# A change to a kernel

A Trainium2 kernel in raw Bass. Each change is traced through the code before it is run; then its result is given, and at the end why.

## The inputs

The reference program's inputs, by name, type and shape:

~~~text
x: float32 [2, 1024, 256]
ctx_512: float32 [2, 64, 128]
g_xattn: float32 [2]
g_ffn: float32 [2]
L0_xattn_ln1_g: float32 [256]
L0_xattn_ln1_b: float32 [256]
L0_xattn_ln2_g: float32 [256]
L0_xattn_ln2_b: float32 [256]
L0_xattn_a1_wq: float32 [16, 256, 32]
L0_xattn_a1_wk: float32 [16, 256, 32]
L0_xattn_a1_wv: float32 [16, 256, 32]
L0_xattn_a1_li1_w: float32 [512, 256]
L0_xattn_a1_li1_b: float32 [256]
L0_xattn_a1_lnx_g: float32 [256]
L0_xattn_a1_lnx_b: float32 [256]
L0_xattn_a1_lny_g: float32 [256]
L0_xattn_a1_lny_b: float32 [256]
L0_xattn_a1_ln3_g: float32 [256]
L0_xattn_a1_ln3_b: float32 [256]
L0_xattn_a1_li2_w: float32 [256, 1024]
L0_xattn_a1_li2_b: float32 [1024]
L0_xattn_a1_li3_w: float32 [1024, 256]
L0_xattn_a1_li3_b: float32 [256]
L0_xattn_a2_wq: float32 [16, 256, 32]
L0_xattn_a2_wk: float32 [16, 128, 32]
L0_xattn_a2_wv: float32 [16, 128, 32]
L0_xattn_a2_li1_w: float32 [512, 256]
L0_xattn_a2_li1_b: float32 [256]
L0_xattn_a2_lnx_g: float32 [256]
L0_xattn_a2_lnx_b: float32 [256]
L0_xattn_a2_lny_g: float32 [128]
L0_xattn_a2_lny_b: float32 [128]
L0_xattn_a2_ln3_g: float32 [256]
L0_xattn_a2_ln3_b: float32 [256]
L0_xattn_a2_li2_w: float32 [256, 1024]
L0_xattn_a2_li2_b: float32 [1024]
L0_xattn_a2_li3_w: float32 [1024, 256]
L0_xattn_a2_li3_b: float32 [256]
L0_ffn_wqkv: float32 [2, 256, 1536]
L0_ffn_q_scale: float32 [2, 64]
L0_ffn_k_scale: float32 [2, 64]
L0_ffn_wo: float32 [2, 512, 256]
L0_ffn_ln_g: float32 [2, 256]
L0_ffn_ln_b: float32 [2, 256]
L0_ffn_w1: float32 [2, 256, 1364]
L0_ffn_b1: float32 [2, 1364]
L0_ffn_w2: float32 [2, 682, 256]
L0_ffn_b2: float32 [2, 256]
L1_xattn_Wq: float32 [256, 256]
L1_xattn_bq: float32 [256]
L1_xattn_Wk: float32 [128, 256]
L1_xattn_bk: float32 [256]
L1_xattn_Wv: float32 [128, 256]
L1_xattn_bv: float32 [256]
L1_xattn_Wo: float32 [256, 256]
L1_xattn_bo: float32 [256]
L1_ffn_norm_weight: float32 [256]
L1_ffn_router_weight: float32 [16, 256]
L1_ffn_router_bias: float32 [16]
L1_ffn_fc1_weight: float32 [16, 1024, 256]
L1_ffn_fc1_bias: float32 [16, 1024]
L1_ffn_fc2_weight: float32 [16, 256, 1024]
L1_ffn_fc2_bias: float32 [16, 256]
~~~

## The kernel

This version passes the check below. Parts that the changes do not touch are left out, as marked.

~~~python
def build(nc, io, out):
    import concourse.bass as bass
    from concourse import mybir
    from collections import namedtuple
    from contextlib import ExitStack
    F32, F16, BF16, U32, I32 = mybir.dt.float32, mybir.dt.float16, mybir.dt.bfloat16, mybir.dt.uint32, mybir.dt.int32
    ALU = mybir.AluOpType
    ACT = mybir.ActivationFunctionType
    X = mybir.AxisListType.X
    P = 128
    B, N, D = io["x"].shape
    TOK = B * N
    NT = TOK // P
    TPB = N // P
    J = 4
    G = NT // J
    GW = J * P
# ... lines 18 to 30 left out
    def sb(name, shape, dt=F32, where=None):
        return (where or stack).enter_context(nc.sbuf_tensor(name, shape, dt))
    def ps(name, shape, where, dt=F32):
        return where.enter_context(nc.psum_tensor(name, shape, dt))
# ... lines 35 to 38 left out
    with stack:
        xres = sb("xres", [P, NT, D])
        x0res = sb("x0res", [P, NT, D])
        ident = sb("ident", [P, P])
# ... lines 43 to 46 left out
        HD = H1 * D1
        MC = HD // P
# ... lines 49 to 57 left out
        def tail_weights(phase, name, c, width=P):
# ... lines 59 to 85 left out
        CT, CD = io["ctx_512"].shape[1:]
# ... lines 87 to 132 left out
        with ExitStack() as c:
# ... lines 134 to 159 left out
            with nc.Block() as block:
# ... lines 161 to 297 left out
                def _(act):
# ... lines 299 to 308 left out
                    def affine(g):
# ... lines 310 to 312 left out
                        for k in range(KD):
                            act.activation(xTs[g % 2][:, k, :], zps[k][:], ACT.Identity, bias=aff[:, 1, k:k + 1],
                                           scale=aff[:, 0, k:k + 1]).then_inc(s.affine_done, 1)
                        for k in range(KD):
                            act.activation(yTs[g % 2][:, k, :], zps[k][:], ACT.Identity, bias=aff[:, 3, k:k + 1],
                                           scale=aff[:, 2, k:k + 1]).then_inc(s.affine_done, 1)
                    def high_part(g, n):
# ... lines 320 to 323 left out
                        act.activation(parts[:, t, 0, m, :], pps[n % 6][:], ACT.Copy,
                                       scale=SCALE1 if t == 0 else 1.0).then_inc(s.hi_done, 1)
# ... lines 326 to 390 left out
        with ExitStack() as c:
            QUAD = 4
            QUADS = B * H1 // QUAD
            UNITS = QUADS * TPB * QUAD
            prob = sb("prob", [P, 3, N], F32, c)
            probT = sb("probT", [P, 6, N], F32, c)
            after = sb("after", [P, P], F32, c)
            negmax = sb("negmax", [P, 4], F32, c)
            rowsum = sb("rowsum", [P, 2, QUAD], F32, c)
            rinv = sb("rinv", [P, 2, QUAD], F32, c)
# ... lines 401 to 403 left out
            def place(n):
# ... lines 405 to 407 left out
            def evac_parts(n):
                j, total = place(n)[2], blocks(n)
                if total <= 4:
                    return [("act" if j % 2 else "dve", 0, total)]
                low, high = ("dve", "act") if total == TPB else ("act", "dve")
# ... lines 413 to 420 left out
            with nc.Block() as block:
# ... lines 422 to 430 left out
                def _(pe):
                    def score(n):
                        quad, i, j = place(n)
                        buf = quad % 2 * QUAD + j
# ... lines 435 to 448 left out
                    def turn(n):
                        i, total = place(n)[1], blocks(n)
# ... lines 451 to 455 left out
                    def weigh(tile):
                        last = tile * QUAD + QUAD - 1
                        quad, i, _ = place(last)
                        total = blocks(last)
                        acc = slots[home(tile)]
                        for who, sem in (("act", s.evac_act), ("dve", s.evac_dve)):
                            if evacuated(who, last):
                                pe.wait_ge(sem, evacuated(who, last))
                        for at in range(total):
                            t = i + 1 + at if at < total - 1 else i
                            if t == i:
                                pe.wait_ge(s.masked, last + 1)
                            for j in range(QUAD):
                                mm = pe.matmul(acc[j * D1:(j + 1) * D1, 512:512 + P], vres[:, quad * QUAD + j, t, :],
                                               probT[:, (tile * QUAD + j) % 6, at * P:(at + 1) * P],
                                               start=(at == 0), stop=(at == total - 1))
                        mm.then_inc(s.pv_done, 1)
                        pe.wait_ge(s.widened, tile + 1)
                        pe.transpose(acc[:, 512 + P:512 + 2 * P], rwide[:, tile % 2, :, :].rearrange("p h d -> p (h d)"),
                                     ident[:]).then_inc(s.r_turned, 1)
# ... lines 476 to 485 left out
                def _(dve):
# ... lines 487 to 491 left out
                    def evacuate(n):
                        for who, lo, hi in evac_parts(n):
                            if who == "dve":
                                dve.wait_ge(s.turned, n + 1)
                                if n >= 6:
                                    dve.wait_ge(s.pv_done, (n - 6) // QUAD + 1)
                                dve.tensor_copy(probT[:, n % 6, lo * P:hi * P], slots[n % 4][:, lo * P:hi * P]).then_inc(s.evac_dve, 1)
# ... lines 499 to 521 left out
                def _(act):
# ... lines 523 to 531 left out
                    def evacuate(n):
                        for who, lo, hi in evac_parts(n):
                            if who == "act":
                                act.wait_ge(s.turned, n + 1)
                                if n >= 6:
                                    act.wait_ge(s.pv_done, (n - 6) // QUAD + 1)
                                act.copy(probT[:, n % 6, lo * P:hi * P], slots[n % 4][:, lo * P:hi * P]).then_inc(s.evac_act, 1)
# ... lines 539 to 552 left out
                def _(pool):
# ... lines 554 to 558 left out
                    for n in range(UNITS):
                        tile, total = n // QUAD, blocks(n)
# ... lines 561 to 574 left out
        def attention_tail(phase, weights, out_T, finish):
# ... lines 576 to 578 left out
            with ExitStack() as c:
# ... lines 580 to 593 left out
                tps = [ps(f"{phase}tps{i}", [P, GW], c) for i in range(4)]
# ... lines 595 to 598 left out
                with nc.Block() as block:
                    @block.gpsimd
                    def _(pool):
# ... lines 602 to 613 left out
                        def sums(g):
# ... lines 615 to 617 left out
                            for j in range(J):
                                pool.tensor_tensor(x1c[:, j, :], x1[:, j, :], x0res[:, g * J + j, :], ALU.add).then_inc(s.sum1, 1)
                            for j in range(J):
                                pool.wait_ge(s.sum1, g * J + j + 1)
                                pool.tensor_tensor(x1c[:, j, :], x1c[:, j, :], b3[:], ALU.add).then_inc(s.sum2, 1)
                        def inverse2(g, q):
                            two = slice(2 * q, 2 * q + 2)
                            pool.wait_ge(s.moments2, g * J + 2 * q + 2)
                            pool.tensor_scalar(var[:, 1, two], mom2[:, two, 1], EPS, None, ALU.add).then_inc(s.var2, 1)
# ... lines 627 to 644 left out
                    def _(dve):
                        def hidden_input(g):
# ... lines 647 to 650 left out
                            for q in range(2):
                                dve.wait_ge(s.p1_done, g * J + 2 * q + 2)
                                dve.tensor_tensor(x1[:, 2 * q:2 * q + 2, :], p1[q][:], xb[:, 2 * q:2 * q + 2, :],
                                                  ALU.add).then_inc(s.x1_done, 1)
# ... lines 655 to 666 left out
                        def result(g):
# ... lines 668 to 670 left out
                            for q in range(2):
                                two = range(2 * q, 2 * q + 2)
                                dve.wait_ge(s.p3_done, g * J + 2 * q + 2)
                                dve.tensor_tensor(y[:, 2 * q:2 * q + 2, :], p3[q][:], x1c[:, 2 * q:2 * q + 2, :],
                                                  ALU.add).then_inc(s.y_done, 1)
                                dve.wait_ge(s.y_done, g * 2 + q + 1)
                                if finish == "gate":
                                    for j in two:
                                        t = g * J + j
                                        dve.scalar_tensor_tensor(out=xres[:, t, :], in0=y[:, j, :], scalar=gate[:, 0:1],
                                                                 in1=xres[:, t, :], op0=ALU.mult, op1=ALU.add).then_inc(s.gated, 1)
# ... lines 682 to 696 left out
                                for j in two:
                                    t = g * J + j
                                    if finish == "norm":
                                        dve.wait_ge(s.scaled, g * J + j + 1)
                                        dve.scalar_tensor_tensor(out=x0res[:, t, :], in0=y[:, j, :], scalar=rs2[:, j:j + 1], in1=nb[:],
                                                                 op0=ALU.mult, op1=ALU.add).then_inc(s.x_out, 1)
# ... lines 703 to 712 left out
                    def _(act):
                        for g in range(G):
                            if g > 0:
                                act.wait_ge(s.h_done, g * FC)
                            for k in range(KD):
                                act.wait_ge(s.z_turned, g * KD + k + 1)
                                act.activation(zT[:, k, :], tps[k][:], ACT.Identity, bias=aff[:, 1, k:k + 1],
                                               scale=aff[:, 0, k:k + 1]).then_inc(s.zT_done, 1)
# ... lines 721 to 727 left out
                    def _(pe):
# ... lines 729 to 736 left out
                        def turn_z(g):
# ... lines 738 to 740 left out
                            for k in range(KD):
                                for j in range(J):
                                    mm = pe.transpose(tps[k][:, j * P:(j + 1) * P], z[:, j, k * P:(k + 1) * P], ident[:])
                                mm.then_inc(s.z_turned, 1)
                        def hidden(g):
                            pe.wait_ge(s.zT_done, g * KD + KD)
                            for f in range(FC):
                                if g * FC + f >= 2:
                                    pe.wait_ge(s.gelu_done, g * FC + f - 1)
                                for k in range(KD):
                                    mm = pe.matmul(tps[2 + f % 2][:], w2[:, k, f * P:(f + 1) * P], zT[:, k, :],
# ... lines 752 to 774 left out
        attention_tail("t1", t1_weights, lambda t, m: ores[:, t // TPB * MC + m, t % TPB * P:(t % TPB + 1) * P], "norm")
        t1ctx.close()
        def cross_attention(phase, H, DK, src, res, weights, affine, biases, scale, ahead):
            W = H * DK
            MC = W // P
            HQ = P // DK
            NW = HQ * CT
            NP2 = H // 2
            WIDE = 2 * DK
            NC = P // WIDE
            LEAD_X, LEAD_Q, LEAD_S = 10, 6, 2
            y, wq, wk, wv, aff, yaff, bq, bk, bv = weights
            with ExitStack() as c:
                yst = sb(phase + "yst", [P, 6], F32, c)
                ymo = sb(phase + "ymo", [P, 2], F32, c)
                yvar = sb(phase + "yvar", [P, 1], F32, c)
                yrs = sb(phase + "yrs", [P, 1], F32, c)
                yn = sb(phase + "yn", [P, CD], F32, c)
                yT = sb(phase + "yT", [P, P], F32, c)
# ... lines 794 to 800 stand in the diff
                vblk = sb(phase + "vblk", [P, B, NP2, 2, DK], F32, c)
                AHEAD = 4
                xst = sb(phase + "xst", [P, AHEAD, 6], F32, c)
                xmo = sb(phase + "xmo", [P, AHEAD, 2], F32, c)
                xvar = sb(phase + "xvar", [P, AHEAD], F32, c)
                xrs = sb(phase + "xrs", [P, AHEAD], F32, c)
                z = sb(phase + "z", [P, 2, D], F32, c)
# ... lines 808 to 825 stand in the diff
                    return n // J * MC + n % J
# ... lines 827 to 832 stand in the diff
                        sp.wait_ge(s.next_in, ahead(sp, s.next_in))
                    @block.gpsimd
                    def _(pool):
                        pool.memset(hmask[:], 1.0).then_inc(s.filled, 1)
                        pool.memset(vmask[:], 1.0).then_inc(s.filled, 1)
                        pool.wait_ge(s.filled, 2)
                        def inverse_deviation(t):
                            pool.wait_ge(s.x_moments, t + 1)
                            r = t % AHEAD
                            pool.tensor_scalar(xvar[:, r:r + 1], xmo[:, r, 1:2], EPS, None, ALU.add).then_inc(s.x_var, 1)
                            pool.wait_ge(s.x_var, t + 1)
                            if t >= AHEAD:
                                pool.wait_ge(s.z_done, t - AHEAD + 1)
                            pool.tensor_tensor(xrs[:, r:r + 1], xvar[:, r:r + 1], power[:, 0:1], ALU.pow).then_inc(s.x_rstd, 1)
                        inverse_deviation(0)
                        if affine:
                            pool.wait_ge(s.y_moments, 1)
                            pool.tensor_scalar(yvar[:], ymo[:, 1:2], EPS, None, ALU.add).then_inc(s.y_var, 1)
                            pool.wait_ge(s.y_var, 1)
                            pool.tensor_tensor(yrs[:], yvar[:], power[:, 0:1], ALU.pow).then_inc(s.y_rstd, 1)
                        for t in range(1, 4):
                            inverse_deviation(t)
                        for mask, width, n in ((hmask, DK, HQ), (vmask, CT, 2)):
                            pool.affine_select(out=mask[:], in_=mask[:], compare_op=ALU.is_ge, fill=0.0, base=0,
                                               pattern=[[-width, n]], channel_multiplier=1).then_inc(s.cut, 1)
                        pool.wait_ge(s.cut, 2)
                        for mask, width, n in ((hmask, DK, HQ), (vmask, CT, 2)):
# ... lines 860 to 866 stand in the diff
                        for b in range(B):
                            pool.tensor_tensor(vblk[:, b, :, :, :],
# ... lines 869 to 876 stand in the diff
                            dve.bn_stats(yst[:], y[:]).then_inc(s.y_stats, 1)
                            dve.wait_ge(s.y_stats, 1)
                            dve.bn_aggr(ymo[:], yst[:]).then_inc(s.y_moments, 1)
                        def y_apply():
                            dve.wait_ge(s.y_rstd, 1)
                            dve.tensor_scalar(yn[:], y[:], ymo[:, 0:1], yrs[:, 0:1], ALU.subtract, ALU.mult).then_inc(s.y_done, 1)
                        def duplicate():
                            dve.wait_ge(s.yT_done, 1)
                            dve.tensor_copy(ydup[:], yT[:].rearrange("p (b t) -> p b t", b=B).unsqueeze(2)
# ... lines 886 to 892 stand in the diff
                                    dve.tensor_copy(v[:, b, :], bank[:, 0:W]).then_inc(s.v_done, 1)
                            dve.wait_ge(s.masks_done, 2)
                            dve.wait_ge(s.kT_done, MC)
                            for b in range(B):
                                for m in range(MC):
                                    dve.tensor_tensor(kblk[:, b, m, :, :],
                                                      kT[:, m, b * CT:(b + 1) * CT].unsqueeze(1).to_broadcast([P, HQ, CT]),
                                                      hmask[:].unsqueeze(2).to_broadcast([P, HQ, CT]), ALU.mult).then_inc(s.k_built, 1)
                        def statistics(t):
                            r = t % AHEAD
# ... lines 903 to 905 left out
                        def normalise(t):
                            dve.wait_ge(s.x_rstd, t + 1)
                            if t >= 2:
                                dve.wait_ge(s.z_turned, t - 1)
# ... lines 910 to 939 stand in the diff
                                normalise(it + LEAD_X + 1)
                            if live(it + LEAD_X + AHEAD):
                                statistics(it + LEAD_X + AHEAD)
                            if it == START + 1 and affine:
                                y_apply()
                            if it == -LEAD_X + 1:
                                duplicate()
                            if it == -LEAD_X + 5:
                                blocks()
                    @block.scalar
                    def _(act):
                        def y_out():
                            act.wait_ge(s.y_turned, 1)
                            if affine:
                                act.activation(yT[:], sps[0][:, 0:P], ACT.Identity, bias=yaff[:, 1:2],
                                               scale=yaff[:, 0:1]).then_inc(s.yT_done, 1)
                            else:
                                act.copy(yT[:], sps[0][:, 0:P]).then_inc(s.yT_done, 1)
                        def keys():
                            act.wait_ge(s.kv_made, 1)
                            for m in range(MC):
                                if biases:
                                    act.activation(kT[:, m, :], sps[1][:, m * P:(m + 1) * P], ACT.Identity,
# ... lines 963 to 978 stand in the diff
                            if g >= 2:
                                act.wait_ge(s.q_done, (g - 1) * MC)
                            if affine:
                                for k in range(KD):
                                    ins = act.activation(xT[:, g % 2, k, j * P:(j + 1) * P], zps[:, k * P:(k + 1) * P], ACT.Identity,
                                                         bias=aff[:, 1, k:k + 1], scale=aff[:, 0, k:k + 1])
                                ins.then_inc(s.xT_done, 1)
                            else:
                                act.copy(xT[:, g % 2, :, j * P:(j + 1) * P],
                                         zps[:].rearrange("p (k t) -> p k t", k=KD)).then_inc(s.xT_done, 1)
                        def queries(n):
# ... lines 990 to 992 left out
                                act.wait_ge(s.scores, J * (g - 1))
                            if biases:
                                act.activation(qT[:, g % 2, m, :], qps[:], ACT.Identity, bias=bq[:, m:m + 1]).then_inc(s.qT_done, 1)
# ... lines 996 to 1010 stand in the diff
                    def _(pe):
                        def turn_y():
                            if affine:
                                pe.wait_ge(s.y_done, 1)
                            pe.transpose(sps[0][:, 0:P], yn[:] if affine else y[:], ident[:]).then_inc(s.y_turned, 1)
                        def keys_values():
# ... lines 1017 to 1032 stand in the diff
                                pe.wait_ge(s.xT_done, t)
                            for k in range(KD):
                                mm = pe.transpose(zps[:, k * P:(k + 1) * P], z[:, t % 2, k * P:(k + 1) * P], ident[:])
                            mm.then_inc(s.z_turned, 1)
# ... lines 1037 to 1042 left out
                                mm = pe.matmul(qps[:], wq[:, k, m * P:(m + 1) * P], xT[:, g % 2, k, :],
                                               start=(k == 0), stop=(k == KD - 1))
                            mm.then_inc(s.q_done, 1)
                        def weigh(t):
# ... lines 1047 to 1064 stand in the diff
                            pe.wait_ge(s.qT_done, MC * (g + 1))
# ... lines 1066 to 1090 stand in the diff
        cross_attention("x2", H1, D1, lambda t: x0res[:, t, :], ores, x2_weights, True, None, SCALE1, t2_ahead)
        attention_tail("t2", t2_weights, lambda t, m: ores[:, t // TPB * MC + m, t % TPB * P:(t % TPB + 1) * P], "gate")
        t2ctx.close()
        x2_ctx.close()
        attn.close()
        DEPTH, _, INNER3 = io["L0_ffn_wqkv"].shape
        HL, DL = INNER3 // 3 // io["L0_ffn_q_scale"].shape[1], io["L0_ffn_q_scale"].shape[1]
# ... lines 1098 to 1101 left out
        def local_attention(l, ahead):
            U = 4
            LEAD_QK, LEAD_X = 3, 4
            HB = N + 1
            SHIFT = B * HB + 1
            ph = f"la{l}"
            with ExitStack() as c:
# ... lines 1109 to 1111 left out
                cosr = sb(ph + "cos", [P, TPB, 2, DL], F32, c)
                sinr = sb(ph + "sin", [P, TPB, 2, DL], F32, c)
# ... lines 1114 to 1125 left out
                qT = sb(ph + "qT", [P, HL // 2, P], F32, c)
                kT = sb(ph + "kT", [P, HL // 2, (U + 1) * P], F32, c)
                v = sb(ph + "v", [P, U, INNER], F32, c)
                nmax = sb(ph + "nx", [P, HL], F32, c)
                rsum = sb(ph + "rs", [P, HL], F32, c)
                rinv = sb(ph + "ri", [P, HL], F32, c)
                rwide = sb(ph + "rw", [P, HL, DL], F32, c)
                rT = sb(ph + "rT", [P, INNER], F32, c)
                prob = sb(ph + "pr", [P, HL, 2 * P], F32, c)
                pT = sb(ph + "pT", [P, HL, 2 * P], F32, c)
                oT = sb(ph + "oT", [P, INNER], F32, c)
                bz = ps(ph + "bz", [P, 512], c)
                bqk = ps(ph + "bqk", [P, 2 * INNER], c)
                bv = ps(ph + "bv", [P, INNER], c)
                bs = ps(ph + "bs", [P, 2048], c)
                s = signals(ph, "@next_in @wo_in @w_in @tab_in @built1 @built2 @built3 @tab1 @x_turned @h_done @qk_done "
                            "@squared @ssum_done @norm_done @clipped @rnorm_done @normed @cos_done @sin_done "
                            "@rotated @qk_turned @qT_done @kT_done @scores @max_done @exp_done @rinv_done @widened @r_turned "
                            "@rT_done @blank @shift_done @p_turned @pT_act @pT_dve @v_ready @v_done @pv_done @o_done @wo_done @x_done")
                def heads(half):
                    return range(half * HL // 2, (half + 1) * HL // 2)
                def slot(h):
                    return 4 * (h // 4) + 2 * (h % 2) + h % 4 // 2
                def live(t):
                    return 0 <= t < NT
                with nc.Block() as block:
# ... lines 1152 to 1161 left out
                    def _(pool):
# ... lines 1163 to 1175 left out
                        pool.tensor_copy(identb[:], ident[:]).then_inc(s.built3, 1)
# ... lines 1177 to 1188 left out
                        def widen(t):
                            pool.wait_ge(s.rinv_done, t + 1)
                            if t > 0:
                                pool.wait_ge(s.r_turned, t)
                            pool.tensor_copy(rwide[:], rinv[:].unsqueeze(2).to_broadcast([P, HL, DL])).then_inc(s.widened, 1)
# ... lines 1194 to 1209 left out
                    def _(dve):
                        dve.wait_ge(s.tab_in, 64)
                        for n in range(2):
                            dve.tensor_tensor(cosr[:, :, n, :], cosr[:, :, n, :],
                                              scl[:, n, :].unsqueeze(1).to_broadcast([P, TPB, DL]), ALU.mult).then_inc(s.tab1, 1)
# ... lines 1215 to 1219 left out
                        def inverse(t):
                            dve.wait_ge(s.exp_done, 2 * t + 2)
                            if t > 0:
                                dve.wait_ge(s.widened, t)
                            dve.reciprocal(rinv[:], rsum[:]).then_inc(s.rinv_done, 1)
                        def early_probs(t):
                            dve.wait_ge(s.p_turned, 2 * t + 1)
                            dve.tensor_copy(pT[:, 0:HL // 2, :].rearrange("p s t -> p (s t)"), bs[:, 0:1024]).then_inc(s.pT_dve, 1)
# ... lines 1228 to 1234 left out
                        def rotary_sum(t):
# ... lines 1236 to 1239 left out
                            dve.tensor_tensor(qr[:], qc[:], qs[:], ALU.add).then_inc(s.rotated, 1)
                        def outputs(t):
                            dve.wait_ge(s.pv_done, 2 * t + 2)
                            dve.wait_ge(s.rT_done, t + 1)
                            if t > 0:
                                dve.wait_ge(s.wo_done, t)
                            dve.tensor_tensor(oT[:], bv[:], rT[:], ALU.mult).then_inc(s.o_done, 1)
                        def squares_sum(t):
# ... lines 1248 to 1250 left out
                            dve.tensor_reduce(ssum[:], sq[:].rearrange("p (h d) -> p h d", d=DL), X, ALU.add).then_inc(s.ssum_done, 1)
                        def row_max(t):
                            for half in range(2):
                                dve.wait_ge(s.scores, 2 * t + half + 1)
                                dve.tensor_reduce(nmax[:, half * HL // 2:(half + 1) * HL // 2],
                                                  bs[:, half * 1024:(half + 1) * 1024].rearrange("p (s t) -> p s t", t=2 * P), X, ALU.max,
                                                  negate=True).then_inc(s.max_done, 1)
                        def normalise(t):
# ... lines 1259 to 1261 left out
                            dve.reciprocal(rnorm[:], rnorm[:]).then_inc(s.rnorm_done, 1)
# ... lines 1263 to 1265 left out
                            dve.tensor_tensor(qn[:], bqk[:].rearrange("p (h d) -> p h d", d=DL),
                                              rnorm[:].unsqueeze(2).to_broadcast([P, 2 * HL, DL]), ALU.mult).then_inc(s.normed, 1)
# ... lines 1268 to 1298 left out
                    def _(act):
# ... lines 1300 to 1332 left out
                        def shifted(t):
                            b, at = t // TPB, t % TPB * P
# ... lines 1335 to 1353 left out
                    def _(pe):
                        pe.wait_ge(s.w_in, 16)
                        pe.wait_ge(s.built1, 5)
                        def shifted_rows(t, k):
                            at = t // TPB * HB + t % TPB * P
                            return hT[:, at:at + P] if k == 0 else hT[:, SHIFT - 1 + at:SHIFT - 1 + at + P]
                        def turn_probs(t):
                            for half in range(2):
                                pe.wait_ge(s.exp_done, 2 * t + half + 1)
                                for n, h in enumerate(heads(half)):
                                    for w in range(2):
                                        mm = pe.transpose(bs[:, half * 1024 + n * 256 + w * P:half * 1024 + n * 256 + (w + 1) * P],
                                                          prob[:, h, w * P:(w + 1) * P], ident[:])
                                mm.then_inc(s.p_turned, 1)
# ... lines 1368 to 1382 left out
                        def weigh(t, half):
                            pe.wait_ge(s.pT_act if half else s.pT_dve, t + 1)
                            pe.wait_ge(s.v_done, min(t + LEAD_QK, NT))
                            for m in range(half * 2, half * 2 + 2):
                                for w, ring in enumerate(((t - 1) % U, t % U)):
                                    for e in range(2):
                                        h = 2 * m + e
                                        mm = pe.matmul(bv[DL * e:DL * e + DL, m * P:(m + 1) * P], v[:, ring, h * DL:(h + 1) * DL],
                                                       pT[:, h, w * P:(w + 1) * P], start=(w == 0), stop=(w == 1))
                            mm.then_inc(s.pv_done, 1)
# ... lines 1393 to 1491 left out
        def gated_ffn(l, weights):
            ph = f"lf{l}"
            NF = len(FCH)
            HALF = D // 2
            w1, w2, b1, b2, aff = weights
            with ExitStack() as c:
# ... lines 1498 to 1506 left out
                tps = [ps(f"{ph}t{i}", [P, GW], c) for i in range(2)]
# ... lines 1508 to 1512 left out
                with nc.Block() as block:
                    @block.gpsimd
                    def _(pool):
# ... lines 1516 to 1520 left out
                        def inverse_deviation(g):
                            pool.wait_ge(s.moments, g * J + J)
                            pool.tensor_scalar(var[:], mom[:, :, 1], EPS, None, ALU.add).then_inc(s.var_done, 1)
                            pool.wait_ge(s.var_done, g + 1)
                            pool.tensor_tensor(rs[:], var[:], power[:, 0:J], ALU.pow).then_inc(s.rstd_done, 1)
# ... lines 1526 to 1581 left out
                    def _(act):
                        for g in range(G):
                            if g > 0:
                                act.wait_ge(s.ag_done, g * NF)
                            for k in range(KD):
                                act.wait_ge(s.z_turned, g * KD + k + 1)
                                act.activation(zT[:, k, :], tps[k][:], ACT.Identity, bias=aff[:, 1, k:k + 1],
                                               scale=aff[:, 0, k:k + 1]).then_inc(s.zT_done, 1)
# ... lines 1590 to 1661 left out
        E = io["L1_ffn_router_bias"].shape[0]
# ... lines 1663 to 1680 left out
        CAP = max(1, -(-TOK // E))
# ... lines 1682 to 1693 left out
        with ExitStack() as c:
# ... lines 1695 to 1698 left out
            share = sb("r_share", [P, J], F32, c)
# ... lines 1700 to 1713 left out
            place = sb("place", [P, CAP], F32, c)
# ... lines 1715 to 1718 left out
            low = sb("k_low", [2 * E, 2 * E], F32, c)
# ... lines 1720 to 2075 left out
                    def weigh(e):
                        if e >= 2:
                            dve.wait_ge(s.added, (e - 1) * 16)
                        dve.wait_ge(x_in[e], 16)
                        dve.tensor_copy(gated[:, e % 2, D:AROW], xe[:, e, D + e:D + e + 1]).then_inc(s.gate_done, 1)
                        dve.wait_ge(s.fc2_done, e + 1)
                        dve.tensor_tensor(gated[:, e % 2, 0:D], by[e % 2][:], b2e[:, e, :], ALU.add).then_inc(s.biased, 1)
                        dve.wait_ge(s.biased, e + 1)
                        dve.tensor_scalar(gated[:, e % 2, 0:D], gated[:, e % 2, 0:D], xe[:, e, D + e:D + e + 1], None,
                                          ALU.mult).then_inc(s.weighted, 1)
# ... lines 2086 to 2181 left out
    half = np.arange(0, dim, 2, dtype=np.float32)
# ... lines 2183 to 2187 left out
    scale = (base[None, :] ** power[:, None]).astype(np.float32)
    cos, sin = np.cos(freqs), np.sin(freqs)
    qk_scale = np.float32(8.0)
    two = lambda a, b: np.concatenate([a, b], axis=-1)
# ... lines 2192 to 2198 left out
    same = own[:, None] == own[None, :]
    before = same & (seg[:, None] < seg[None, :])
    slot = np.tile(np.arange(lanes)[None, :], (lanes, 1))
    of = own[:, None] == np.arange(experts)[None, :]
    start = (seg * (tokens // (lanes // experts)))[:, None]
    return np.concatenate([before, same, slot, of, start], axis=1).astype(np.float32)
def kernel(**inputs):
# ... lines 2206 to 2226 left out
    for name, a in given.items():
        arrays["in_" + name] = a
        io[name] = nc.dram_tensor("in_" + name, a.shape, mybir.dt.from_np(a.dtype), kind="ExternalInput").ap()
# ... lines 2230 to 2232 left out
~~~

## The check

Each version is built for the chip and then run in the instruction-level simulator with its race detector on. The run must end, and the outputs must be finite and agree with the reference within bounds. A version can fail by a data race, a semaphore race, a deadlock, NaN or inf, wrong values, a read of memory that it has not written, or a refusal by the build. The simulator fills memory that was never written with NaN and refuses most reads of bytes that still belong to an earlier tile. The race detector takes semaphore waits and drains, with what follows from them, as order. Queue order serves between TensorE's matmuls and transposes, except in the row-tile case below; on another engine it does not order a compute instruction's write after an earlier compute instruction's read, whatever the distance. It also counts as data races, when nothing orders them, two engines on one PSUM bank and 32-partition quadrant, reads included; two matmuls from different row tiles of one tiling mode into one bank and quadrant; and two Pool instructions in which different Q7 cores both read or both write the same 16 partitions, the cores being counted from each operand's start partition. A wait on an engine's compute instruction covers its earlier compute instructions. Most reads of SBUF or PSUM bytes last written under another tensor's name are refused, padding included.

## Change 1, to the kernel above

~~~diff
--- before.py
+++ after.py
@@ -794,7 +794,6 @@
                 ydup = sb(phase + "ydup", [P, B, 2, CT], F32, c)
                 hmask = sb(phase + "hmask", [P, HQ], F32, c)
                 vmask = sb(phase + "vmask", [P, 2], F32, c)
-                ones = sb(phase + "ones", [P, 2, DK], F32, c)
                 kT = sb(phase + "kT", [P, MC, P], F32, c)
                 kblk = sb(phase + "kblk", [P, B, MC, HQ, CT], F32, c)
                 v = sb(phase + "v", [P, B, W], F32, c)
@@ -808,18 +807,20 @@
                 xT = sb(phase + "xT", [P, 2, KD, GW], F32, c)
                 qT = sb(phase + "qT", [P, 2, MC, GW], F32, c)
                 nmax = sb(phase + "nmax", [P, 2, H], F32, c)
-                prob = sb(phase + "prob", [P, 2, H * CT], F32, c)
+                NPB = 3
+                prob = sb(phase + "prob", [P, NPB, H * CT], F32, c)
                 pT = sb(phase + "pT", [P, 2, H * CT], F32, c)
-                rinv = sb(phase + "rinv", [P, MC * P], F32, c)
+                total = sb(phase + "total", [P, 2, H], F32, c)
+                rinv = sb(phase + "rinv", [P, 2, H], F32, c)
                 sps = [ps(f"{phase}s{i}", [P, H * CT], c) for i in range(2)]
                 zps = ps(phase + "z_ps", [P, KD * P], c)
                 qps = ps(phase + "q_ps", [P, GW], c)
                 ops = ps(phase + "o_ps", [P, 512], c)
-                dps = ps(phase + "d_ps", [P, 512], c)
+                tps = ps(phase + "t_ps", [P, 512], c)
                 s = signals(phase, "@next_in @filled @cut @masks_done @y_stats @y_moments @y_var @y_rstd @y_done @y_turned "
                             "@yT_done @ydup_done @kv_made @kT_done @v_done @k_built @v_built @x_stats @x_moments @x_var "
                             "@x_rstd @z_done @z_turned @xT_done @q_done @qT_done @scores @max_done @prob_ready @exp_done "
-                            "@p_turned @pT_done @pv_done @rinv_done @out_done")
+                            "@p_turned @pT_done @pv_done @totalled @rinv_done @shared @out_done")
                 def live(t):
                     return 0 <= t < NT
                 def chunk(n):
@@ -827,6 +828,10 @@
                 def asked(n):
                     return live(n) and n % J < MC
                 START = -LEAD_X - AHEAD
+                HALF, HH = P // 2, HQ // 2
+                def spot(r):
+                    m, place = 2 * r // HQ, 2 * r % HQ
+                    return (place // HH * MC * HH + m * HH + place % HH) // 2
                 with nc.Block() as block:
                     @block.sync
                     def _(sp):
@@ -860,7 +865,6 @@
                             pool.affine_select(out=mask[:], in_=mask[:], compare_op=ALU.is_ge, fill=0.0, base=width - 1,
                                                pattern=[[width, n]], channel_multiplier=-1).then_inc(s.masks_done, 1)
                         pool.wait_ge(s.masks_done, 2)
-                        pool.tensor_copy(ones[:], vmask[:].unsqueeze(2).to_broadcast([P, 2, DK])).then_inc(s.v_built, 1)
                         for t in range(4, 8):
                             inverse_deviation(t)
                         pool.wait_ge(s.v_done, B)
@@ -869,8 +873,18 @@
                                                v[:, b, :].rearrange("p (r q d) -> p r q d", r=NP2, q=2),
                                                vmask[:].unsqueeze(1).unsqueeze(3).to_broadcast([P, NP2, 2, DK]),
                                                ALU.mult).then_inc(s.v_built, 1)
-                        for t in range(8, NT):
+                        def share(t):
+                            pool.wait_ge(s.rinv_done, t + 1)
+                            for half in range(2):
+                                part = prob[:, t % NPB, half * 512:(half + 1) * 512].rearrange("p (h t) -> p h t", h=H // 2)
+                                pool.tensor_tensor(part, part, rinv[:, t % 2, half * H // 2:(half + 1) * H // 2].unsqueeze(2)
+                                                   .to_broadcast([P, H // 2, CT]), ALU.mult).then_inc(s.shared, 1)
+                        for t in range(8, LEAD_X + AHEAD):
                             inverse_deviation(t)
+                        for t in range(NT):
+                            share(t)
+                            if live(t + LEAD_X + AHEAD):
+                                inverse_deviation(t + LEAD_X + AHEAD)
                     @block.vector
                     def _(dve):
                         def y_norm():
@@ -886,7 +900,7 @@
                                             .to_broadcast([P, B, 2, CT])).then_inc(s.ydup_done, 1)
                         def blocks():
                             dve.wait_ge(s.kv_made, 1)
-                            for b, bank in enumerate((ops, dps)):
+                            for b, bank in enumerate((ops, tps)):
                                 if biases:
                                     dve.tensor_tensor(v[:, b, :], bank[:, 0:W], bv[:], ALU.add).then_inc(s.v_done, 1)
                                 else:
@@ -910,30 +924,29 @@
                             r = t % AHEAD
                             dve.tensor_scalar(z[:, t % 2, :], src(t), xmo[:, r, 0:1], xrs[:, r:r + 1],
                                               ALU.subtract, ALU.mult).then_inc(s.z_done, 1)
+                        def heads(buf):
+                            return buf.rearrange("p (h t) -> p h t", h=H)
                         def top(t):
                             dve.wait_ge(s.scores, t + 1)
-                            dve.tensor_reduce(nmax[:, t % 2, :], sps[t % 2][:].rearrange("p (h t) -> p h t", h=H),
-                                              X, ALU.max, negate=True).then_inc(s.max_done, 1)
+                            dve.tensor_reduce(nmax[:, t % 2, :], heads(sps[t % 2][:]), X, ALU.max, negate=True).then_inc(s.max_done, 1)
                             dve.wait_ge(s.max_done, t + 1)
-                            if t >= 2:
-                                dve.wait_ge(s.p_turned, 2 * (t - 1))
-                            dve.tensor_tensor(prob[:, t % 2, :].rearrange("p (h t) -> p h t", h=H),
-                                              sps[t % 2][:].rearrange("p (h t) -> p h t", h=H),
+                            if t >= NPB:
+                                dve.wait_ge(s.p_turned, 2 * (t - NPB) + 2)
+                            dve.tensor_tensor(heads(prob[:, t % NPB, :]), heads(sps[t % 2][:]),
                                               nmax[:, t % 2, :].unsqueeze(2).to_broadcast([P, H, CT]),
                                               ALU.add).then_inc(s.prob_ready, 1)
-                        def outputs(t):
-                            dve.wait_ge(s.pv_done, t + 1)
-                            dve.reciprocal(rinv[:], dps[:, 0:MC * P]).then_inc(s.rinv_done, 1)
-                            dve.wait_ge(s.rinv_done, t + 1)
-                            at = t % TPB * P
-                            dve.tensor_tensor(res[:, t // TPB * MC:(t // TPB + 1) * MC, at:at + P],
-                                              ops[:, 0:MC * P].rearrange("p (m t) -> p m t", m=MC),
-                                              rinv[:].rearrange("p (m t) -> p m t", m=MC), ALU.mult).then_inc(s.out_done, 1)
+                        def shares(t):
+                            dve.wait_ge(s.exp_done, t + 1)
+                            dve.tensor_reduce(total[:, t % 2, :], heads(prob[:, t % NPB, :]), X, ALU.add).then_inc(s.totalled, 1)
+                            dve.wait_ge(s.totalled, t + 1)
+                            if t >= 2:
+                                dve.wait_ge(s.shared, 2 * (t - 2) + 2)
+                            dve.reciprocal(rinv[:, t % 2, :], total[:, t % 2, :]).then_inc(s.rinv_done, 1)
                         for it in range(START, NT + 1):
                             if it == START + 1 and affine:
                                 y_norm()
-                            if live(it - 1):
-                                outputs(it - 1)
+                            if live(it):
+                                shares(it)
                             if live(it + 1):
                                 top(it + 1)
                             if live(it + LEAD_X + 1):
@@ -963,16 +976,19 @@
                                                    bias=bk[:, m:m + 1]).then_inc(s.kT_done, 1)
                                 else:
                                     act.copy(kT[:, m, :], sps[1][:, m * P:(m + 1) * P]).then_inc(s.kT_done, 1)
-                        def evacuate(t):
-                            for half in range(2):
-                                act.wait_ge(s.p_turned, 2 * t + half + 1)
-                                if t >= 2:
-                                    act.wait_ge(s.pv_done, t - 1)
-                                act.copy(pT[:, t % 2, half * 512:(half + 1) * 512],
-                                         sps[t % 2][:, half * 512:(half + 1) * 512]).then_inc(s.pT_done, 1)
+                        def evacuate(t, half):
+                            act.wait_ge(s.p_turned, 2 * t + half + 1)
+                            if t >= 2:
+                                act.wait_ge(s.pv_done, t - 1)
+                            act.copy(pT[:, t % 2, half * 512:(half + 1) * 512], tps[:]).then_inc(s.pT_done, 1)
                         def exponent(t):
                             act.wait_ge(s.prob_ready, t + 1)
-                            act.activation(prob[:, t % 2, :], prob[:, t % 2, :], ACT.Exp, scale=scale).then_inc(s.exp_done, 1)
+                            act.activation(prob[:, t % NPB, :], prob[:, t % NPB, :], ACT.Exp, scale=scale).then_inc(s.exp_done, 1)
+                        def outputs(t):
+                            act.wait_ge(s.pv_done, t + 1)
+                            at = t % TPB * P
+                            act.copy(res[:, t // TPB * MC:(t // TPB + 1) * MC, at:at + P],
+                                     ops[:, 0:MC * P].rearrange("p (m t) -> p m t", m=MC)).then_inc(s.out_done, 1)
                         def inputs(t):
                             g, j = t // J, t % J
                             act.wait_ge(s.z_turned, t + 1)
@@ -996,15 +1012,19 @@
                             else:
                                 act.copy(qT[:, g % 2, m, :], qps[:]).then_inc(s.qT_done, 1)
                         y_out()
-                        for it in range(START, NT + 1):
-                            if live(it):
-                                evacuate(it)
+                        for it in range(START, NT + 2):
+                            if live(it - 1):
+                                evacuate(it - 1, 0)
                             if live(it + 1):
                                 exponent(it + 1)
+                            if live(it - 2):
+                                outputs(it - 2)
                             if live(it + LEAD_X):
                                 inputs(it + LEAD_X)
                             if it == -LEAD_X + 3:
                                 keys()
+                            if live(it - 1):
+                                evacuate(it - 1, 1)
                             if asked(it + LEAD_Q):
                                 queries(it + LEAD_Q)
                     @block.tensor
@@ -1017,16 +1037,20 @@
                             pe.wait_ge(s.ydup_done, 1)
                             for m in range(MC):
                                 pe.matmul(sps[1][:, m * P:(m + 1) * P], wk[:, m * P:(m + 1) * P], yT[:], start=True, stop=True)
-                            for b, bank in enumerate((ops, dps)):
+                            for b, bank in enumerate((ops, tps)):
                                 mm = pe.matmul(bank[:, 0:W], ydup[:, b, :, :].rearrange("p r t -> p (r t)"), wv[:],
                                                start=True, stop=True)
                             mm.then_inc(s.kv_made, 1)
-                        def turn_probs(t):
-                            pe.wait_ge(s.exp_done, t + 1)
-                            for half in range(2):
-                                for r in range(half * NP2 // 2, (half + 1) * NP2 // 2):
-                                    mm = pe.transpose(sps[t % 2][:, r * P:(r + 1) * P], prob[:, t % 2, r * P:(r + 1) * P], ident[:])
-                                mm.then_inc(s.p_turned, 1)
+                        def turn_probs(t, half):
+                            pe.wait_ge(s.shared, 2 * t + half + 1)
+                            if t == 0 and half == 0:
+                                pe.wait_ge(s.v_done, B)
+                            if t > 0 or half == 1:
+                                pe.wait_ge(s.pT_done, 2 * t + half)
+                            for r in range(NP2 // 2):
+                                at = (half * NP2 // 2 + r) * P
+                                mm = pe.transpose(tps[:, r * P:(r + 1) * P], prob[:, t % NPB, at:at + P], ident[:])
+                            mm.then_inc(s.p_turned, 1)
                         def turn_z(t):
                             pe.wait_ge(s.z_done, t + 1)
                             if t > 0:
@@ -1047,18 +1071,15 @@
                             b = t // TPB
                             pe.wait_ge(s.pT_done, 2 * t + 2)
                             if t == 0:
-                                pe.wait_ge(s.v_built, B + 1)
+                                pe.wait_ge(s.v_built, B)
                             else:
                                 pe.wait_ge(s.out_done, t)
                             for m in range(MC):
                                 for a in range(NC):
                                     r = a * MC + m
-                                    pe.matmul(ops[a * WIDE:(a + 1) * WIDE, m * P:(m + 1) * P],
-                                              vblk[:, b, r, :, :].rearrange("p q d -> p (q d)"),
-                                              pT[:, t % 2, r * P:(r + 1) * P], start=True, stop=True)
-                            for a in range(NC):
-                                mm = pe.matmul(dps[a * WIDE:(a + 1) * WIDE, 0:MC * P], ones[:].rearrange("p q d -> p (q d)"),
-                                               pT[:, t % 2, a * MC * P:(a + 1) * MC * P], start=True, stop=True)
+                                    mm = pe.matmul(ops[a * WIDE:(a + 1) * WIDE, m * P:(m + 1) * P],
+                                                   vblk[:, b, r, :, :].rearrange("p q d -> p (q d)"),
+                                                   pT[:, t % 2, spot(r) * P:(spot(r) + 1) * P], start=True, stop=True)
                             mm.then_inc(s.pv_done, 1)
                         def score(t):
                             b, g, j = t // TPB, t // J, t % J
@@ -1066,25 +1087,31 @@
                             if t < 2:
                                 pe.wait_ge(s.k_built, B * MC)
                             else:
-                                pe.wait_ge(s.pT_done, 2 * (t - 1))
+                                pe.wait_ge(s.prob_ready, t - 1)
                             for m in range(MC):
-                                mm = pe.matmul(sps[t % 2][:, m * NW:(m + 1) * NW], qT[:, g % 2, m, j * P:(j + 1) * P],
-                                               kblk[:, b, m, :, :].rearrange("p q t -> p (q t)"), start=True, stop=True)
+                                for e in range(2):
+                                    at = (e * MC + m) * HH * CT
+                                    mm = pe.matmul(sps[t % 2][:, at:at + HH * CT],
+                                                   qT[e * HALF:(e + 1) * HALF, g % 2, m, j * P:(j + 1) * P],
+                                                   kblk[e * HALF:(e + 1) * HALF, b, m, e * HH:(e + 1) * HH, :]
+                                                   .rearrange("p q t -> p (q t)"), start=True, stop=True)
                             mm.then_inc(s.scores, 1)
                         turn_y()
-                        for it in range(START, NT):
-                            if live(it):
-                                turn_probs(it)
+                        for it in range(START, NT + 1):
+                            if live(it - 1):
+                                turn_probs(it - 1, 0)
                             if live(it + LEAD_X):
                                 turn_z(it + LEAD_X)
                             if it == -LEAD_X + 3:
                                 keys_values()
                             if asked(it + LEAD_Q):
                                 project(it + LEAD_Q)
-                            if live(it):
-                                weigh(it)
+                            if live(it - 1):
+                                turn_probs(it - 1, 1)
                             if live(it + LEAD_S):
                                 score(it + LEAD_S)
+                            if live(it - 1):
+                                weigh(it - 1)
                 release(s)
         t2ctx = ExitStack()
         t2_weights, t2_ahead = tail_weights("t2", "L0_xattn_a2_", t2ctx, 2 * D1)
~~~

### Trace

1. The hunks in order.
 - Allocation: `ones` goes. `prob` gets `NPB = 3` slots, `total` and `rinv` are `[P, 2, H]`, and bank `dps` becomes `tps`. Signals `totalled` and `shared` are added, and `spot`, `HALF`, `HH` defined.
 - Pool: the `ones` copy (one `v_built` count) goes. `share(t)` multiplies `prob` by `rinv` in place, interleaved with `inverse_deviation`.
 - DVE: `blocks` reads `tps`. `top` uses three slots, and `outputs` is replaced by `shares`.
 - ACT: `evacuate(t, half)` reads `tps`, `outputs` copies `ops` into `res`, and the loop runs to NT+1.
 - PE: `turn_probs(t, half)` writes `tps`, `weigh` uses `spot` and waits `v_built` B, `score` splits by row halves, and the loop runs to NT.

2. Shapes. `vmask` with two groups of CT over 128 rows gives CT = 64, and `yT` split into b and t gives B = 2. The two 512-column halves of `pT` give H*CT = 1024, so H = 16. `QUAD` = 4 heads with `acc[j * D1:...]` fill 128 rows, so DK = D1 = 32. Then HQ = 4, MC = 4, NP2 = 8, WIDE = 64, NC = 2, HH = 2, HALF = 64.

3. PSUM: each `sps` is 4 KiB, two banks. Two of them with `zps`, `qps`, `ops`, `tps` at a bank each give eight banks (KD*P at most 512). The bank count is the old one. SBUF grows by 4096 + 128 + 128 − 2048 − 256 = 2048 bytes. That is small, and the total cannot be formed.

4. Score order. Do the two row tiles meet in a bank? `at = (e * MC + m) * HH * CT` is (4e+m)*128. e=0 covers columns 0..511, the first bank; e=1 covers 512..1023, the second. Every later tile in the same buffer repeats this. Earlier full-row writes (`turn_y` to `sps[0]`, `wk` products to `sps[1]`) are read by ACT before `kT_done`, which `blocks` awaits before `k_built`, which `score(0)` and `score(1)` await. No bank is shared by two row tiles. Both operands start at partition 0 or 64 with K = 64, so the row group matches.

5. Are the scores the same? `hmask` leaves head q only on rows 32q..32q+31. Half e holds heads 2e and 2e+1 of chunk m, exactly the `kblk[..., e * HH:(e + 1) * HH, :]` selected. The dropped rows were zeros.

6. `spot`: head 4m+2e+x sits at position 8e+2m+x. Pair r = 2m+e should be at block 4e+m. For r=0 `spot` gives 0; r=1: m=0, place=2, (8+0+0)/2 = 4; r=5: m=2, place 2, (8+4)/2 = 6; r=7 gives 7. All agree, so `vblk` pair r meets its own probabilities.

7. `score` overwrite: `pe.wait_ge(s.prob_ready, t - 1)` means `top(t-2)` has finished. That instruction is DVE's last read of `sps[t % 2]`, and its reduce lies earlier on the same engine. ACT no longer reads `sps` in the loop. `scores` is raised by the last e=1 matmul; the tensor engine page of the Trainium skill says matmuls complete in program order, so it covers e=0.

8. `prob` ring. `top(t)` writes slot t%3 after `p_turned` 2(t-3)+2: for t=3 that is 2, both halves of tile 0 transposed. Transposing followed `shared`, which followed `rinv_done`, `totalled` and `exp_done`, so every older access of the slot is covered. Slots 0 to 2 are first written by `top(0..2)` under this name.

9. `shares`. The reduce waits `exp_done` t+1. Could `total[t % 2]` be overwritten while `reciprocal(t-2)` still reads? `top(t-1)` and `top(t)` follow that reciprocal on DVE, and `dve.wait_ge(s.max_done, t + 1)` in `top(t)` covers it; `top(t)` precedes `shares(t)`. For `rinv`, `shared` 2(t-2)+2 covers both Pool reads of tile t-2. The read of `total` waits `totalled`. `nmax[t % 2]` is covered by the `max_done` wait in `top(t-1)`.

10. Pool `share`. `part` is [128, 8, 64], `rinv` columns 0:8 and 8:16 broadcast to the same shape, all SBUF from partition 0, so each core stays on its partitions. `rinv_done` t+1 follows the exponent write and the sum's read. The second half's write is disjoint from the first half's transpose.

11. `tps` traffic. Tile 0, half 0 waits `v_done` B, so DVE has left the bank. Half 1 of tile 0 waits `pT_done` 1; tile 1 half 0 waits 2; tile t half 1 waits 2t+1. Each is the evacuation just before. ACT waits `p_turned` 2t+half+1. PE and ACT never overlap on the bank. `pT[t % 2]` is rewritten after `pv_done` t-1, that is `weigh(t-2)`.

12. `ops`. `weigh(0)` comes after `v_built` B, which follows `v_done`. Pool now raises it exactly B times. `weigh(t)` waits `out_done` t, raised by ACT `outputs(t-1)` after `pv_done` t. `dps` has no remaining user, nor has `ones`. After `v_done` only PE and ACT touch the bank.

13. Deadlock, middle iteration it.
 - PE: `turn(it-1,0)` needs Pool's `share(it-1)`, hence DVE `shares(it-1)` of iteration it-1, hence ACT `exponent(it-1)` of it-2.
 - ACT: `evacuate(it-1,0)` needs that turn. `exponent(it+1)` needs `top(it+1)` of DVE's iteration it, which needs `score(it+1)` from PE's it-1 and `p_turned` of tile it-2, also PE's it-1.
 - ACT `outputs(it-2)` needs `weigh(it-2)`, PE's it-1.
 - PE `turn(it-1,1)` needs only `evacuate(it-1,0)`, which ACT issues first. `weigh(it-1)` needs `outputs(it-2)` and `evacuate(it-1,1)`, both in ACT's iteration it and waiting on earlier PE work.
 No cycle appears.

14. Pool interleaving. DVE `normalise(it+11)` needs `inverse_deviation(it+11)`, placed after `share(it-3)`, whose `rinv` is produced in DVE's it-3. `inverse_deviation(t+14)` needs `statistics(t+14)` of DVE's iteration t and `normalise(t+10)` of t-1. At the start, tiles 8..13 need DVE iterations −6..−1 only. The loop of `range(8, LEAD_X + AHEAD)` has no `live` test: would NT below 14 hang Pool? NT is a multiple of J. N comes from `io["x"].shape`, 1024 in the inputs list. The attention slots, with accumulators at columns 512..767 and a split path above 4 blocks, suit TPB = 8, NT = 16.

15. Last trips. For NT = 16, DVE `shares(15)` is at 15; PE turns and weighs 15 at it=16; ACT evacuates at 16 and runs `outputs(15)` at 17, inside `range(START, NT + 2)`. Pool shares 0..15. All are produced and consumed.

16. Values. Dividing by the head's sum before the value product equals dividing after it. With NP2, the `ops` row layout is unchanged, and `res` gets all four chunks. The sum includes the maximum's exp of 0 and so is not zero.

17. Forecast. No fault follows from the printed lines. The riskiest access is the split row-tile write of `sps`, closed by `at = (e * MC + m) * HH * CT`, which gives each half its own bank. Remaining doubt is the 2 KiB of SBUF. A pass is expected.

Verdict before the run: it passes the check (chance of passing: 83 in 100).

### Result

The version passed the check. It also gave the right result on a Trainium2 chip.

## Why change 1 passed

A near version failed with a data race:

~~~text
PsumBankConflict: PSUM bank conflict (core 0): PE WRITE(x2s0) and the earlier PE WRITE(x2s0) both use PSUM bank 0, partitions 0-31, and nothing orders them: the earlier instruction is PE instruction #3334 and engine PE is only synchronized with PE instructions through #3327. PSUM collision: two Tensor Engine matmuls from different row tiles (stationary operands at SBUF partitions 0 and 64, tiling mode 64x128) write the same PSUM bank quadrant (partitions 0-127 and 0-127) without ordering. The PE array runs different row tiles of one tiling mode concurrently; on trn2 this is NRT error 1004 (PSUM_COLLISION) at 4 or more fp32 columns per matmul and silently wrong sums at 1-2 columns.
[cut]
~~~

From that version to this one:

~~~diff
--- before.py
+++ after.py
@@ -829,4 +829,8 @@
                     return live(n) and n % J < MC
                 START = -LEAD_X - AHEAD
+                HALF, HH = P // 2, HQ // 2
+                def spot(r):
+                    m, place = 2 * r // HQ, 2 * r % HQ
+                    return (place // HH * MC * HH + m * HH + place % HH) // 2
                 with nc.Block() as block:
                     @block.sync
@@ -1076,5 +1080,5 @@
                                     mm = pe.matmul(ops[a * WIDE:(a + 1) * WIDE, m * P:(m + 1) * P],
                                                    vblk[:, b, r, :, :].rearrange("p q d -> p (q d)"),
-                                                   pT[:, t % 2, r * P:(r + 1) * P], start=True, stop=True)
+                                                   pT[:, t % 2, spot(r) * P:(spot(r) + 1) * P], start=True, stop=True)
                             mm.then_inc(s.pv_done, 1)
                         def score(t):
@@ -1085,13 +1089,11 @@
                             else:
                                 pe.wait_ge(s.prob_ready, t - 1)
-                            HALF, HH = P // 2, HQ // 2
-                            for low in range(2):
-                                for i in range(MC // 2):
-                                    for m, e in ((i, low), (i + MC // 2, 1 - low)):
-                                        at = m * NW + e * HH * CT
-                                        mm = pe.matmul(sps[t % 2][:, at:at + HH * CT],
-                                                       qT[e * HALF:(e + 1) * HALF, g % 2, m, j * P:(j + 1) * P],
-                                                       kblk[e * HALF:(e + 1) * HALF, b, m, e * HH:(e + 1) * HH, :]
-                                                       .rearrange("p q t -> p (q t)"), start=True, stop=True)
+                            for m in range(MC):
+                                for e in range(2):
+                                    at = (e * MC + m) * HH * CT
+                                    mm = pe.matmul(sps[t % 2][:, at:at + HH * CT],
+                                                   qT[e * HALF:(e + 1) * HALF, g % 2, m, j * P:(j + 1) * P],
+                                                   kblk[e * HALF:(e + 1) * HALF, b, m, e * HH:(e + 1) * HH, :]
+                                                   .rearrange("p q t -> p (q t)"), start=True, stop=True)
                             mm.then_inc(s.scores, 1)
                         turn_y()
~~~

The riskiest new access is the score product split into row tiles. Its halves start at partition 0 or 64 and run in one tiling mode, and the Trainium skill says different row tiles of one mode must not write one PSUM bank and quadrant together; the message states the same rule. This version keeps them apart with `at = (e * MC + m) * HH * CT`. With MC = 4, HH = 2, CT = 64 that is (4e + m)·128, so the e = 0 tiles fill columns 0 to 511 (first bank) and the e = 1 tiles 512 to 1023 (second bank).

The near version used `at = m * NW + e * HH * CT`, or 256m + 128e. Chunks 0 and 1 then lie in the first bank for both e. Its order at `low` = 0 is (0,0), (2,1), (1,0), (3,1), and at `low` = 1 (0,1) goes into the first bank from row tile 64, with nothing but queue order after (1,0) from row tile 0. The message reports such a pair, bank 0 and partitions 0 and 64; likely (1,0) and (0,1).

The moved columns permute the heads, and `spot(r)` sends each value pair to its block, 4e + m for r = 2m + e. Reuse of a buffer is ordered by `pe.wait_ge(s.prob_ready, t - 1)`.

The trace in hindsight. The forecast was right. Step 4 decided it, with steps 6 and 7 closing head order and reuse. Step 7 is false in "ACT no longer reads `sps` in the loop": `keys()` reads `sps[1]` there once, at `it == -LEAD_X + 3`, and the `k_built` wait of step 4 covers that read. A second false step is 13, "`turn(it-1,1)` needs only `evacuate(it-1,0)`". It also waits `pe.wait_ge(s.shared, 2 * t + half + 1)`, the second `share` product; Pool issues that from the same `share(it-1)`, so no cycle follows. The 2048 bytes of step 3, the `spot` values of step 6 and the iteration offsets of step 14 recount correctly. NT = 16 in steps 14 and 15 follows from the shape of `x` in the inputs list; the pass settles that Pool does not hang there and that the 2 KiB fits.

To carry over. When a matmul is split into row tiles, work out the PSUM bank of each output slice and see that no bank and quadrant takes two row tiles of one tiling mode without a wait or an explicit drain between them. If the columns move for that, check that the later reader's index follows the new order.
